# Self-attention prologue: the first pair's row maxima, early projections and low halves taken out of the main loop and spread over more PSUM banks and engines

A Trainium2 kernel in raw Bass, reviewed for correctness before it was run.

## The reference

~~~python
import numpy as np
import jax
import jax.numpy as jnp
def _softmax(x, axis=-1):
    return jax.nn.softmax(x, axis=axis)
def _gelu(x):
    return jax.nn.gelu(x, approximate=True)
def _silu(x):
    return jax.nn.silu(x)
def _sigmoid(x):
    return jax.nn.sigmoid(x)
def _layernorm(x, axis=-1, eps=1e-05):
    m = jnp.mean(x, axis=axis, keepdims=True)
    v = jnp.var(x, axis=axis, keepdims=True)
    return (x - m) / jnp.sqrt(v + eps)
def _scatter_add(tgt, idx, src, axis=0):
    return tgt.at[idx].add(src)
def _segment_sum(src, seg, n):
    return jax.ops.segment_sum(src, seg, n)
kernel_name = 'mk_pixart_seq_d1_seqx_r4_4d4d7d'
def setup_inputs(seed: int=0):
    np.random.seed(seed)
    _w = jnp.asarray
    def _rec_inputs():
        import jax
        import jax.numpy as jnp
        _rk = jax.random.key(seed)
        x = -0.0005207 + 1.001 * jax.random.normal(jax.random.fold_in(_rk, 1), (4, 1024, 256), jnp.float32)
        _lenS = 1024 - jax.random.randint(jax.random.fold_in(_rk, 7), (4,), 0, max(1, 1024 // 4) + 1, jnp.int32)
        _lenS2 = 77 - jax.random.randint(jax.random.fold_in(_rk, 8), (4,), 0, max(1, 77 // 4) + 1, jnp.int32)
        cond_1024 = 0.000887014 + 1.03683 * jax.random.normal(jax.random.fold_in(_rk, 11), (4, 256), jnp.float32)
        _ctx_768P = jax.random.normal(jax.random.fold_in(_rk, 12), (4, 16, 192), jnp.float32)
        _ctx_768c = jax.random.dirichlet(jax.random.fold_in(_rk, 512), 0.3 * jnp.ones((16,), jnp.float32), (4, 77))
        _ctx_768t = jnp.einsum('bsk,bkd->bsd', _ctx_768c, _ctx_768P)
        _ctx_768t = _ctx_768t * jax.lax.rsqrt(jnp.mean(jnp.square(_ctx_768t)) + 1e-12) * 0.953939
        ctx_768 = 0.000599585 + 1.00006 * (_ctx_768t + 0.3 * jax.random.normal(jax.random.fold_in(_rk, 612), (4, 77, 192), jnp.float32))
        return (x, cond_1024, ctx_768)
    x, cond_1024, ctx_768 = _rec_inputs()
    def _L0_xcond_setup():
        import jax, jax.numpy as jnp
        import numpy as np
        B, N, M = (2, 256, 128)
        D, H, DH = (256, 16, 64)
        MID = H * DH
        DC = 192
        MULT = 4
        EPS = 1e-05
        def _ln(x, w, b):
            mu = jnp.mean(x, -1, keepdims=True)
            var = jnp.mean((x - mu) ** 2, -1, keepdims=True)
            return (x - mu) * jax.lax.rsqrt(var + EPS) * w + b
        def _sincos(n, d):
            inv = 1.0 / 10000.0 ** (jnp.arange(0, d, 2, dtype=jnp.float32) / d)
            ang = jnp.arange(n, dtype=jnp.float32)[:, None] * inv[None, :]
            return (jnp.sin(ang), jnp.cos(ang))
        def _rope(x, sin, cos):
            s = sin[None, None]
            c = cos[None, None]
            xe = x[..., ::2]
            xo = x[..., 1::2]
            re = xe * c - xo * s
            ro = xe * s + xo * c
            return jnp.stack((re, ro), axis=-1).reshape(x.shape)
        def _heads(t):
            b, n, _ = t.shape
            return t.reshape(b, n, H, DH).transpose(0, 2, 1, 3)
        def _attn(xq, ctx, wq, wkv, wo, bo):
            q = _heads(xq @ wq)
            k, v = jnp.split(ctx @ wkv, 2, axis=-1)
            k = _heads(k)
            v = _heads(v)
            sq, cq = _sincos(q.shape[2], DH)
            sk, ck = _sincos(k.shape[2], DH)
            q = _rope(q, sq, cq)
            k = _rope(k, sk, ck)
            sim = jnp.einsum('bhnd,bhmd->bhnm', q, k) * DH ** (-0.5)
            a = jax.nn.softmax(sim, axis=-1)
            o = jnp.einsum('bhnm,bhmd->bhnd', a, v)
            o = o.transpose(0, 2, 1, 3).reshape(xq.shape[0], xq.shape[1], MID)
            return o @ wo + bo
        def _adaln(x, c, lw, lb, gw, gb, bw, bb):
            g = (c @ gw + gb)[:, None, :]
            bt = (c @ bw + bb)[:, None, :]
            return _ln(x, lw, lb) * (1.0 + g) + bt
        ks = jax.random.split(jax.random.key(seed), 24)
        s = 0.02
        inp = {'x': jax.random.normal(ks[0], (B, N, D), jnp.float32), 'cond': jax.random.normal(ks[1], (B, D), jnp.float32), 'context': jax.random.normal(ks[2], (B, M, DC), jnp.float32), 'ln1_w': jnp.ones((D,), jnp.float32), 'ln1_b': jnp.zeros((D,), jnp.float32), 'g1_w': jax.random.normal(ks[3], (D, D), jnp.float32) * s, 'g1_b': jnp.zeros((D,), jnp.float32), 'b1_w': jax.random.normal(ks[4], (D, D), jnp.float32) * s, 'b1_b': jnp.zeros((D,), jnp.float32), 'ln2_w': jnp.ones((D,), jnp.float32), 'ln2_b': jnp.zeros((D,), jnp.float32), 'g2_w': jax.random.normal(ks[5], (D, D), jnp.float32) * s, 'g2_b': jnp.zeros((D,), jnp.float32), 'b2_w': jax.random.normal(ks[6], (D, D), jnp.float32) * s, 'b2_b': jnp.zeros((D,), jnp.float32), 'sa_wq': jax.random.normal(ks[7], (D, MID), jnp.float32) * s, 'sa_wkv': jax.random.normal(ks[8], (D, 2 * MID), jnp.float32) * s, 'sa_wo': jax.random.normal(ks[9], (MID, D), jnp.float32) * s, 'sa_bo': jnp.zeros((D,), jnp.float32), 'ca_lnc_w': jnp.ones((DC,), jnp.float32), 'ca_lnc_b': jnp.zeros((DC,), jnp.float32), 'ca_wq': jax.random.normal(ks[10], (D, MID), jnp.float32) * s, 'ca_wkv': jax.random.normal(ks[11], (DC, 2 * MID), jnp.float32) * s, 'ca_wo': jax.random.normal(ks[12], (MID, D), jnp.float32) * s, 'ca_bo': jnp.zeros((D,), jnp.float32), 'ff_w1': jax.random.normal(ks[13], (D, MULT * D), jnp.float32) * s, 'ff_b1': jnp.zeros((MULT * D,), jnp.float32), 'ff_w2': jax.random.normal(ks[14], (MULT * D, D), jnp.float32) * s, 'ff_b2': jnp.zeros((D,), jnp.float32)}
        return inp
    _L0_xcond_all = _L0_xcond_setup()
    _L0_xcond_in = {k: v for k, v in _L0_xcond_all.items() if k in ('ln1_w', 'ln1_b', 'g1_w', 'g1_b', 'b1_w', 'b1_b', 'ln2_w', 'ln2_b', 'g2_w', 'g2_b', 'b2_w', 'b2_b', 'sa_wq', 'sa_wkv', 'sa_wo', 'sa_bo', 'ca_lnc_w', 'ca_lnc_b', 'ca_wq', 'ca_wkv', 'ca_wo', 'ca_bo', 'ff_w1', 'ff_b1', 'ff_w2', 'ff_b2')}
    del _L0_xcond_all
    return {'x': x, 'cond_1024': cond_1024, 'ctx_768': ctx_768, 'L0_xcond_ln1_w': _L0_xcond_in['ln1_w'], 'L0_xcond_ln1_b': _L0_xcond_in['ln1_b'], 'L0_xcond_g1_w': _L0_xcond_in['g1_w'], 'L0_xcond_g1_b': _L0_xcond_in['g1_b'], 'L0_xcond_b1_w': _L0_xcond_in['b1_w'], 'L0_xcond_b1_b': _L0_xcond_in['b1_b'], 'L0_xcond_ln2_w': _L0_xcond_in['ln2_w'], 'L0_xcond_ln2_b': _L0_xcond_in['ln2_b'], 'L0_xcond_g2_w': _L0_xcond_in['g2_w'], 'L0_xcond_g2_b': _L0_xcond_in['g2_b'], 'L0_xcond_b2_w': _L0_xcond_in['b2_w'], 'L0_xcond_b2_b': _L0_xcond_in['b2_b'], 'L0_xcond_sa_wq': _L0_xcond_in['sa_wq'], 'L0_xcond_sa_wkv': _L0_xcond_in['sa_wkv'], 'L0_xcond_sa_wo': _L0_xcond_in['sa_wo'], 'L0_xcond_sa_bo': _L0_xcond_in['sa_bo'], 'L0_xcond_ca_lnc_w': _L0_xcond_in['ca_lnc_w'], 'L0_xcond_ca_lnc_b': _L0_xcond_in['ca_lnc_b'], 'L0_xcond_ca_wq': _L0_xcond_in['ca_wq'], 'L0_xcond_ca_wkv': _L0_xcond_in['ca_wkv'], 'L0_xcond_ca_wo': _L0_xcond_in['ca_wo'], 'L0_xcond_ca_bo': _L0_xcond_in['ca_bo'], 'L0_xcond_ff_w1': _L0_xcond_in['ff_w1'], 'L0_xcond_ff_b1': _L0_xcond_in['ff_b1'], 'L0_xcond_ff_w2': _L0_xcond_in['ff_w2'], 'L0_xcond_ff_b2': _L0_xcond_in['ff_b2']}
def reference(x, cond_1024, ctx_768, L0_xcond_ln1_w, L0_xcond_ln1_b, L0_xcond_g1_w, L0_xcond_g1_b, L0_xcond_b1_w, L0_xcond_b1_b, L0_xcond_ln2_w, L0_xcond_ln2_b, L0_xcond_g2_w, L0_xcond_g2_b, L0_xcond_b2_w, L0_xcond_b2_b, L0_xcond_sa_wq, L0_xcond_sa_wkv, L0_xcond_sa_wo, L0_xcond_sa_bo, L0_xcond_ca_lnc_w, L0_xcond_ca_lnc_b, L0_xcond_ca_wq, L0_xcond_ca_wkv, L0_xcond_ca_wo, L0_xcond_ca_bo, L0_xcond_ff_w1, L0_xcond_ff_b1, L0_xcond_ff_w2, L0_xcond_ff_b2):
    import jax
    import jax.numpy as jnp
    def _L0_xcond_ref(x, cond, context, ln1_w, ln1_b, g1_w, g1_b, b1_w, b1_b, ln2_w, ln2_b, g2_w, g2_b, b2_w, b2_b, sa_wq, sa_wkv, sa_wo, sa_bo, ca_lnc_w, ca_lnc_b, ca_wq, ca_wkv, ca_wo, ca_bo, ff_w1, ff_b1, ff_w2, ff_b2):
        import jax, jax.numpy as jnp
        import numpy as np
        B, N, M = (2, 256, 128)
        D, H, DH = (256, 16, 64)
        MID = H * DH
        DC = 192
        MULT = 4
        EPS = 1e-05
        def _ln(x, w, b):
            mu = jnp.mean(x, -1, keepdims=True)
            var = jnp.mean((x - mu) ** 2, -1, keepdims=True)
            return (x - mu) * jax.lax.rsqrt(var + EPS) * w + b
        def _sincos(n, d):
            inv = 1.0 / 10000.0 ** (jnp.arange(0, d, 2, dtype=jnp.float32) / d)
            ang = jnp.arange(n, dtype=jnp.float32)[:, None] * inv[None, :]
            return (jnp.sin(ang), jnp.cos(ang))
        def _rope(x, sin, cos):
            s = sin[None, None]
            c = cos[None, None]
            xe = x[..., ::2]
            xo = x[..., 1::2]
            re = xe * c - xo * s
            ro = xe * s + xo * c
            return jnp.stack((re, ro), axis=-1).reshape(x.shape)
        def _heads(t):
            b, n, _ = t.shape
            return t.reshape(b, n, H, DH).transpose(0, 2, 1, 3)
        def _attn(xq, ctx, wq, wkv, wo, bo):
            q = _heads(xq @ wq)
            k, v = jnp.split(ctx @ wkv, 2, axis=-1)
            k = _heads(k)
            v = _heads(v)
            sq, cq = _sincos(q.shape[2], DH)
            sk, ck = _sincos(k.shape[2], DH)
            q = _rope(q, sq, cq)
            k = _rope(k, sk, ck)
            sim = jnp.einsum('bhnd,bhmd->bhnm', q, k) * DH ** (-0.5)
            a = jax.nn.softmax(sim, axis=-1)
            o = jnp.einsum('bhnm,bhmd->bhnd', a, v)
            o = o.transpose(0, 2, 1, 3).reshape(xq.shape[0], xq.shape[1], MID)
            return o @ wo + bo
        def _adaln(x, c, lw, lb, gw, gb, bw, bb):
            g = (c @ gw + gb)[:, None, :]
            bt = (c @ bw + bb)[:, None, :]
            return _ln(x, lw, lb) * (1.0 + g) + bt
        attn_in = _adaln(x, cond, ln1_w, ln1_b, g1_w, g1_b, b1_w, b1_b)
        x = _attn(attn_in, attn_in, sa_wq, sa_wkv, sa_wo, sa_bo) + x
        cross_in = _adaln(x, cond, ln1_w, ln1_b, g1_w, g1_b, b1_w, b1_b)
        ctx_n = _ln(context, ca_lnc_w, ca_lnc_b)
        x = _attn(cross_in, ctx_n, ca_wq, ca_wkv, ca_wo, ca_bo) + x
        ffn_in = _adaln(x, cond, ln2_w, ln2_b, g2_w, g2_b, b2_w, b2_b)
        h = jax.nn.gelu(ffn_in @ ff_w1 + ff_b1, approximate=False)
        x = h @ ff_w2 + ff_b2 + x
        return x
    x = _L0_xcond_ref(x, cond_1024, ctx_768, L0_xcond_ln1_w, L0_xcond_ln1_b, L0_xcond_g1_w, L0_xcond_g1_b, L0_xcond_b1_w, L0_xcond_b1_b, L0_xcond_ln2_w, L0_xcond_ln2_b, L0_xcond_g2_w, L0_xcond_g2_b, L0_xcond_b2_w, L0_xcond_b2_b, L0_xcond_sa_wq, L0_xcond_sa_wkv, L0_xcond_sa_wo, L0_xcond_sa_bo, L0_xcond_ca_lnc_w, L0_xcond_ca_lnc_b, L0_xcond_ca_wq, L0_xcond_ca_wkv, L0_xcond_ca_wo, L0_xcond_ca_bo, L0_xcond_ff_w1, L0_xcond_ff_b1, L0_xcond_ff_w2, L0_xcond_ff_b2)
    return x
_drawn_inputs = setup_inputs
def setup_inputs(seed=0):
    import zlib
    import numpy as np
    out = dict(_drawn_inputs(seed))
    spreads = {'L0_xcond_ln1_w': (1.0, 0.6),
     'L0_xcond_ln1_b': (0.0, 0.384),
     'L0_xcond_g1_b': (0.0, 0.8),
     'L0_xcond_b1_b': (0.0, 0.358),
     'L0_xcond_ln2_w': (1.0, 0.6),
     'L0_xcond_ln2_b': (0.0, 0.618),
     'L0_xcond_g2_b': (0.0, 0.694),
     'L0_xcond_b2_b': (0.0, 0.764),
     'L0_xcond_sa_bo': (0.0, 0.1),
     'L0_xcond_ca_lnc_w': (1.0, 0.6),
     'L0_xcond_ca_lnc_b': (0.0, 0.531),
     'L0_xcond_ca_bo': (0.0, 0.1),
     'L0_xcond_ff_b1': (0.0, 0.273),
     'L0_xcond_ff_b2': (0.0, 0.1)}
    factors = {'L0_xcond_g1_w': 7.962, 'L0_xcond_sa_wq': 8.0, 'L0_xcond_ca_wq': 8.0}
    for name, (base, spread) in spreads.items():
        noise = np.random.default_rng([zlib.crc32(name.encode()), seed]).standard_normal(out[name].shape)
        drawn = base * np.exp(spread * noise) if base else spread * noise
        out[name] = jnp.asarray(drawn.astype(out[name].dtype))
    for name, factor in factors.items():
        out[name] = (out[name] * factor).astype(out[name].dtype)
    return out
~~~

## The kernel before

This version passed the check below.

Parts that the change does not touch are left out, as marked.

~~~python
from contextlib import ExitStack
import numpy as np
import concourse.bass as bass
from concourse import mybir
F32 = mybir.dt.float32
F16 = mybir.dt.float16
ALU = mybir.AluOpType
ACT = mybir.ActivationFunctionType
AX_X = mybir.AxisListType.X
P = 128
B, N, D = 4, 1024, 256
M, DC = 77, 192
H, DH = 16, 64
MID = H * DH
HID = 4 * D
PAIRS = H // 2
TT = N // P
KD = D // P
KM = MID // P
HALF = N // 2
DH2 = 2 * DH
EPS = 1e-5
WS = 64.0
MS = 64.0
# ... lines 25 to 28 left out
def prepare(nc, tag, consts, x_src, cond, norm, weights, xT_hi, xT_lo, context=None):
    lnw, lnb, gw, gb, bw, bb = norm
    with ExitStack() as ctx:
        def sb(name, shape, dt=F32):
            return ctx.enter_context(nc.sbuf_tensor(f"{tag}_{name}", shape, dt))
        sems = []
        ctx.callback(clear_semaphores, nc, sems)
        def sem(name):
            sems.append(nc.alloc_semaphore(f"{tag}_{name}"))
# ... lines 38 to 56 left out
        ps_gate = ctx.enter_context(nc.psum_tensor(f"{tag}_gate", [P, 2, KD, B], F32))
        ps_t = [ctx.enter_context(nc.psum_tensor(f"{tag}_t{i}", [P, HALF], F32)) for i in range(4)]
# ... lines 59 to 73 left out
        VARIANCE, STEPS = 3, 8
        first_w = [0, 0] + [len(weights) * n // (B - 1) for n in range(1, B)]
        if context is not None:
# ... lines 77 to 84 left out
            ps_c = [ctx.enter_context(nc.psum_tensor(f"{tag}_c{k}", [P, HALF], F32)) for k in range(2)]
# ... lines 86 to 88 left out
        def _(sp):
# ... lines 90 to 92 left out
            for k in range(KD):
                sp.dma_start(condT[:, k, :], cond[:, k * P:(k + 1) * P].rearrange("b p -> p b"),
                             allow_slow_non_contiguous=True).then_inc(s_par, 16)
            for i, w in enumerate((gw, bw)):
                sp.dma_start(gates[:, i], w.rearrange("(k p) n -> p k n", p=P)).then_inc(s_par, 16)
            for i, v in enumerate((lnw, lnb, gb, bb)):
                sp.dma_start(cols[:, i, :], v.rearrange("(k p) -> p k", p=P),
                             allow_slow_non_contiguous=True).then_inc(s_par, 16)
            for b in range(1, B):
                sp.dma_start(xs[:, b], x_v[b]).then_inc(s_x[b], 16)
# ... lines 103 to 111 left out
        @block.gpsimd
        def _(pool):
            for b in range(B):
                for n in range(4):
                    k, h = n // 2, n % 2
                    pool.wait_ge(s_hi, 4 * b + n + 1)
                    pool.tensor_tensor(xT_lo[:, b, k, h * HALF:(h + 1) * HALF], xn[:, n, :],
                                       xT_hi[:, b, k, h * HALF:(h + 1) * HALF], ALU.subtract).then_inc(s_lo, 1)
        @block.scalar
        def _(act):
# ... lines 122 to 135 left out
            for b in range(B):
                if b + 2 < B:
                    deviations(b + 2)
                for n in range(4):
                    k, h = n // 2, n % 2
                    act.wait_ge(s_xn, 4 * b + n + 1)
                    act.activation(xT_hi[:, b, k, h * HALF:(h + 1) * HALF], xn[:, n, :], ACT.Copy).then_inc(s_hi, 1)
                if b + 2 < B:
                    normalise(b + 2)
# ... lines 145 to 153 left out
                for src, w_hi, _, n in ((*w, n) for n, w in enumerate(weights) if first_w[b] <= n < first_w[b + 1]):
                    rows = min(P, src.shape[0])
                    act.activation(w_hi[0:rows], staged[0:rows, n, :], ACT.Copy, scale=WS).then_inc(s_whi, 1)
        @block.tensor
        def _(pe):
# ... lines 159 to 183 left out
        def _(dve):
# ... lines 185 to 239 left out
            def weights_low(b):
                for n in range(first_w[b], first_w[b + 1]):
# ... lines 242 to 244 left out
                    dve.scalar_tensor_tensor(out=w_lo[0:rows], in0=staged[0:rows, n, :], scalar=WS,
                                             in1=w_hi[0:rows], op0=ALU.mult, op1=ALU.subtract).then_inc(s_wlo, 1)
            if context is not None:
                dve.memset(cT_hi[DC - P:P, :, 1, :], 0.0)
# ... lines 249 to 258 left out
            for b in range(B):
# ... lines 260 to 262 left out
                for n in range(4):
                    dve.wait_ge(s_tr, 4 * b + n + 1)
                    if b >= 1:
                        dve.wait_ge(s_lo, 4 * (b - 1) + n + 1)
                    dve.tensor_scalar(xn[:, n, :], ps_t[n][:, :], gam[:, n // 2, b:b + 1], bet[:, n // 2, b:b + 1],
                                      ALU.mult, ALU.add).then_inc(s_xn, 1)
# ... lines 269 to 275 left out
            if context is not None:
                for k, rows, src in c_parts:
                    dve.wait_ge(s_chi, k + 1)
                    dve.tensor_tensor(cT_lo[0:rows, :, k, :], src.rearrange("p (b m) -> p b m", m=M),
                                      cT_hi[0:rows, :, k, :], ALU.subtract).then_inc(s_clo, 1)
def pair_at(j):
    if isinstance(j, int):
        return j // PAIRS % B, bass.ds(j % PAIRS * P, P)
    return (j >> 3) & (B - 1), bass.ds((j & (PAIRS - 1)) * P, P)
def split_product(pe, out, k_tiles, lhs, rhs, lhs_at, rhs_at, start=True, stop=True):
    terms = [(k, a, b) for k in k_tiles for a, b in ((0, 0), (1, 0), (0, 1))]
    for i, (k, a, b) in enumerate(terms):
# ... lines 288 to 290 left out
def output_projection(pe, o_hi, o_lo, wo, ps_y, s_y, s_yr, b, s_ot, parts):
# ... lines 292 to 299 left out
    for t in range(4):
        if t == 0:
            pe.wait_ge(s_ot, 1 + parts * (KM * b + last) + 1)
        product(t, (last,), False, True).then_inc(s_y, 1)
    pe.wait_ge(s_ot, 1 + parts * KM * (b + 1))
    for t in range(4, TT):
        pe.wait_ge(s_yr, 1 + TT * b + t - 3)
        product(t, range(KM), True, True).then_inc(s_y, 1)
def self_attention(nc, consts, x_src, x_dst, bo, xT, wq, wk, wv, wo):
    NK = N // P
    G = B * PAIRS
    ropeC, ropeS, ones32 = consts["ropeC"], consts["ropeS"], consts["ones32"]
    K_AT, Q_AT = (0, 1), (4, 5)
    V_FIRST, V_SECOND = NK - 1, 2
    Y_AT = {1: (0,), 2: (1,), 3: (2, 3), 4: (4,), 5: (5,), 6: (6, 7)}
    with ExitStack() as ctx:
        def sb(name, shape, dt=F32):
            return ctx.enter_context(nc.sbuf_tensor(f"sa_{name}", shape, dt))
        def ps(name, shape):
            return ctx.enter_context(nc.psum_tensor(f"sa_{name}", shape, F32))
        def sem(name):
            return ctx.enter_context(nc.semaphore(f"sa_{name}"))
# ... lines 322 to 382 left out
        s_y = sem("s_y")
        s_yr = sem("s_yr")
        s_out = sem("s_out")
        block = ctx.enter_context(nc.Block())
        scratch = nc.dram_tensor("sa_scratch", (4, HALF), F32, kind="Internal").ap()
        x_v = x_src.rearrange("b (t p) d -> b p t d", p=P)
        y_v = x_dst.rearrange("b (t p) d -> b p t d", p=P)
        def half(c):
            return slice(c * HALF, (c + 1) * HALF)
        def rows(x):
            return slice(DH * x, DH * x + DH)
        def projected(j, i, c):
            return ps_s[c][:, half(i)] if j == 0 else turn[0]
        def v_bank(c):
            return turn[0] if c else ps_s[0][:, 0:HALF]
        def y_tiles(g, kt):
            if g < PAIRS or g >= G or g % PAIRS != 1:
                return []
            return [(g // PAIRS - 1, t) for t in Y_AT.get(kt, ())]
        def y_bank(b, t):
            if b < B - 1:
                return turn[0 if t in (2, 6) else 1][:, 0:D]
            places = [ps_s[0][:, 0:D], ps_s[0][:, HALF:HALF + D], ps_s[1][:, 0:D], ps_s[1][:, HALF:HALF + D],
                      turn[0][:, 0:D], turn[1][:, 0:D], ps_o[:, 0:D], ps_o[:, HALF:HALF + D]]
            return places[t]
        def order(kt):
            return (1, 0) if kt == 0 else (0, 1)
        def score_count(g, kt, c):
            return 2 * NK * g + 2 * kt + order(kt).index(c) + 1
        def late_norm(g):
            return g >= PAIRS and g % PAIRS == 1
        @block.sync
        def _(sp):
            def swap(j, i):
                sp.wait_ge(s_kq_r[i], 2 * j + 2)
                sp.dma_start(swp[0:P:2, i, :], raw[1:P:2, i, :]).then_inc(s_swap[i], 16)
                sp.dma_start(swp[1:P:2, i, :], raw[0:P:2, i, :]).then_inc(s_swap[i], 16)
            def line(j):
                sp.wait_ge(s_mt_r, j + 1)
                for x in range(2):
                    sp.dma_start(m_line[DH * x:DH * x + 1, :], m_rows[TT * x:TT * x + TT, :]).then_inc(s_line, 16)
# ... lines 424 to 437 left out
            sp.dma_start(bo_row[:, 0, :], bo.partition_broadcast(P)).then_inc(s_bo, 16)
            sp.dma_start(ident[:], consts["identity"]).then_inc(s_bo, 16)
            sp.dma_start(xr[:], x_v[0]).then_inc(s_x, 16)
            for i in range(2):
# ... lines 442 to 462 left out
            gather_sums(G - 1)
            spread_inverses(G - 1)
            for t in range(TT):
                sp.wait_ge(s_yr, TT * (B - 1) + t + 1)
                sp.dma_start(y_v[B - 1][:, t, :], xr[:, t, :]).then_inc(s_out, 16)
            sp.wait_ge(s_out, 16 * (B - 1 + TT))
            for i in range(2):
                sp.wait_ge(s_swap[i], 32 * G)
            sp.wait_ge(s_line, 32 * G)
            sp.wait_ge(s_inv, 64 * G)
        @block.gpsimd
        def _(pool):
            pool.wait_ge(s_bo, 32)
            for g in range(G):
                if 3 <= g % PAIRS < 5:
                    b, h = g // PAIRS, slice(g % PAIRS * 4 - 12, g % PAIRS * 4 - 8)
                    pool.wait_ge(s_x, 16 * (b + 1))
                    pool.tensor_tensor(xr[:, h, :], xr[:, h, :], bo_row[:].broadcast_to([P, TT // 2, D]),
                                       ALU.add).then_inc(s_xb, 1)
        @block.tensor
        def _(pe):
            def project(j, i, c):
                b, pair = j // PAIRS, j % PAIRS
                cols = slice(pair * P, (pair + 1) * P)
                split_product(pe, projected(j, i, c), range(KD), (wk, wq)[i], xT, lambda k: (slice(None), k, cols),
                              lambda k: (slice(None), b, k, half(c))).then_inc(s_kq[i], 1)
            def project_v(j, c):
                b, pair = j // PAIRS, j % PAIRS
                cols = slice(pair * P, (pair + 1) * P)
                for q in range(4):
                    ks = slice((4 * c + q) * P, (4 * c + q + 1) * P)
                    ins = split_product(pe, v_bank(c)[:, q * P:(q + 1) * P], range(KD), xT, wv,
                                        lambda k, ks=ks: (slice(None), b, k, ks),
                                        lambda k: (slice(None), k, cols))
                ins.then_inc(s_v, 1)
            def differences(j, t):
                for x in range(2):
                    ins = pe.matmul(turn[x], hi[rows(x), j % 3, 1, t * P:(t + 1) * P], kd[rows(x), j % 2, :],
                                    start=True, stop=True)
                ins.then_inc(s_diff, 1)
            def bases(j, t):
                pe.wait_ge(s_rise, TT * j + t + 1)
                for x in range(2):
                    ins = pe.matmul(turn[x], hi[rows(x), j % 3, 1, t * P:(t + 1) * P], hi[rows(x), j % 3, 0, 0:HALF],
                                    start=True, stop=True)
                ins.then_inc(s_base, 1)
            def scores(g, kt, c, shifted=True):
                if kt >= 1:
                    pe.wait_ge(s_p, score_count(g, kt - 1, c))
                elif c == 0:
                    pe.wait_ge(s_v_r, 2 * g + 1)
                elif g >= 1:
                    pe.wait_ge(s_p, score_count(g - 1, NK - 1, c))
                ks, s = slice(kt * P, (kt + 1) * P), g % 3
                for n, (k, q) in enumerate(((hi, hi), (hi, lo), (lo, hi))):
                    for x in range(2):
                        pe.matmul(ps_s[c][:, half(x)], k[rows(x), s, 0, ks], q[rows(x), s, 1, half(c)],
                                  start=(n == 0), stop=False)
                if shifted:
                    shift(c)
            def shift(c):
                for x in range(2):
                    ins = pe.matmul(ps_s[c][:, half(x)], m_ones[rows(x), :], m_line[rows(x), half(c)],
                                    start=False, stop=True)
                ins.then_inc(s_st, 1)
            def values(g, kt, c):
                pe.wait_ge(s_p, score_count(g, kt, c))
                if kt == 0 and g >= 1:
                    pe.wait_ge(s_oev, 2 * (g - 1) + c + 1)
                if kt == 0:
                    pe.wait_ge(s_v_r, 2 * g + 1)
                if kt == NK // 2:
                    pe.wait_ge(s_v_r, 2 * g + 2)
                for x in range(2):
                    ins = pe.matmul(ps_o[rows(x), half(c)], v_pair[:, kt, rows(x)],
# ... lines 538 to 545 left out
                        ins = pe.matmul(turn[1][32 * n:32 * n + 32, :], ones32[:, 0:32], acc[:, c, half(x)],
                                        start=True, stop=True)
                ins.then_inc(s_sum, 1)
            def output(b, t, ks, start, stop):
                ts = slice(t * P, (t + 1) * P)
                return split_product(pe, y_bank(b, t), ks, (o_hi, o_lo), wo, lambda k: (slice(None), k, ts),
                                     lambda k: (slice(None), k, slice(None)), start, stop)
            def maxima_free(j, t, n):
                pe.wait_ge(s_max, 2 * TT * j + 2 * t + n)
            for i in range(2):
                for c in range(2):
                    project(0, i, c)
            for c in range(2):
                if c == 1:
                    pe.wait_ge(s_kq_r[1], 3)
                project(1, 1, c)
            pe.wait_ge(s_init, 3)
            pe.wait_ge(s_bo, 32)
            for g in range(-1, G):
                j = g + 1
                for kt in range(NK):
                    if j < G:
                        if kt == 0:
                            pe.wait_ge(s_kd, j + 1)
                            pe.wait_ge(s_hi[0], j + 1)
                            pe.wait_ge(s_hi[1], j + 1)
                            if g == -1:
                                pe.wait_ge(s_kq_r[1], 4)
                            else:
                                pe.wait_ge(s_mt_r, g + 1)
                        else:
                            maxima_free(j, kt - 1, 2)
                            if kt - 1 in K_AT and g + 2 < G:
                                pe.wait_ge(s_kq_r[0], 2 * (g + 2) + K_AT.index(kt - 1) + 1)
                            if kt - 1 in Q_AT and g + 3 < G:
                                pe.wait_ge(s_kq_r[1], 2 * (g + 3) + Q_AT.index(kt - 1) + 1)
                            if kt - 1 == V_SECOND and g >= 0:
                                pe.wait_ge(s_v_r, 2 * g + 2)
                            if kt == 1 and g >= 1:
                                pe.wait_ge(s_sum_r, g)
                            for b, t in y_tiles(g, kt - 1):
                                pe.wait_ge(s_yr, TT * b + t + 1)
                        differences(j, kt)
                    if g >= 0:
                        if kt == 0:
                            pe.wait_ge(s_lo[0], g + 1)
                            pe.wait_ge(s_lo[1], g + 1)
                        for c in order(kt):
                            scores(g, kt, c, shifted=(kt > 0))
# ... lines 595 to 613 left out
                            maxima_free(j, kt, 2)
                        totals(g - 1)
                    for b, t in y_tiles(g, kt):
                        maxima_free(j, kt, 2)
                        if t == 0:
                            pe.wait_ge(s_ot, 2 * PAIRS * (b + 1))
                        output(b, t, range(KM), True, True).then_inc(s_y, 1)
                    if last[0] >= 0:
                        values(*last, 1)
                    if kt == V_FIRST and j < G:
                        maxima_free(j, kt, 2)
                        pe.transpose(turn[1][0:2 * TT, 0:P], mx[:, j % 2, :], ident[:, :]).then_inc(s_mt, 1)
                        if g >= 0:
                            pe.wait_ge(s_p, score_count(g, kt, 0))
                        project_v(j, 0)
            for c in range(2):
                values(G - 1, NK - 1, c)
            totals(G - 1)
            last = KM - 1
            pe.wait_ge(s_ot, 2 * (G - 1))
            pe.wait_ge(s_p, 2 * NK * G)
            for t in range(TT):
                if t == 5:
                    pe.wait_ge(s_sum_r, G)
                if t == 6:
                    pe.wait_ge(s_oev, 2 * G)
                output(B - 1, t, range(last), True, False)
            for t in range(TT):
                pe.wait_ge(s_ot, 2 * (G - 1) + 1 + t // 4)
                output(B - 1, t, (last,), False, True).then_inc(s_y, 1)
        @block.scalar
        def _(act):
            def evacuate_kq(j, i, c):
                act.wait_ge(s_kq[i], 2 * j + c + 1)
                if j >= 1:
                    act.wait_ge(s_lo[i], j)
                act.activation(raw[:, i, half(c)], projected(j, i, c), ACT.Copy,
                               scale=1.0 / WS).then_inc(s_kq_r[i], 1)
            def evacuate_v(j, c):
                act.wait_ge(s_v, 2 * j + c + 1)
                act.activation(v_pair[:, 4 * c:4 * c + 4, :], v_bank(c).rearrange("p (a b) -> p a b", b=P),
                               ACT.Copy, scale=1.0 / WS).then_inc(s_v_r, 1)
            def high(j, i):
                act.wait_ge(s_rot[i], j + 1)
                act.activation(hi[:, j % 3, i, :], raw[:, i, :], ACT.Copy).then_inc(s_hi[i], 1)
            def rises(j, t):
                act.wait_ge(s_diff, TT * j + t + 1)
                act.activation(rise[:], ps_t[:], ACT.Relu).then_inc(s_rise, 1)
            def row(j):
                act.wait_ge(s_mt, j + 1)
                act.activation(m_rows[:], turn[1][0:2 * TT, 0:P], ACT.Copy, scale=-1.0 / MS).then_inc(s_mt_r, 1)
            def exponentials(g, kt, c):
                act.wait_ge(s_st, score_count(g, kt, c))
                if NK * g + kt >= 2:
                    gp, kp = (g, kt - 2) if kt >= 2 else (g - 1, kt + NK - 2)
                    act.wait_ge(s_pv, 2 * NK * gp + 2 * kp + c + 1)
                    act.wait_ge(s_acc[c], (NK - 1) * gp + max(1, kp))
                act.activation(probs[:, kt % 2, c, :], ps_s[c][:, :], ACT.Exp,
                               scale=float(DH) ** -0.5).then_inc(s_p, 1)
            def evacuate_o(g, c):
                act.wait_ge(s_pv, 2 * NK * (g + 1) - 1 + c)
                if g >= 1:
                    act.wait_ge(s_ot, 2 * (g - 1) + c + 1)
                act.activation(o_pair[:, half(c)], ps_o[:, half(c)], ACT.Copy).then_inc(s_oev, 1)
            def evacuate_sums(g):
                act.wait_ge(s_sum, g + 1)
                if g >= 1:
                    act.wait_ge(s_few, 64 * g)
                act.activation(sums[:], turn[1], ACT.Copy).then_inc(s_sum_r, 1)
            for i in range(2):
                for c in range(2):
                    evacuate_kq(0, i, c)
            high(0, 0)
            high(0, 1)
            for c in range(2):
                evacuate_kq(1, 1, c)
            for g in range(-1, G):
                j = g + 1
                for kt in range(NK):
                    if j < G:
                        rises(j, kt)
                    if g >= 0:
                        for c in order(kt):
                            exponentials(g, kt, c)
                    if kt == 0 and g >= 1:
                        evacuate_o(g - 1, 0)
                    if kt == 1 and g + 2 < G:
                        high(g + 2, 1)
                    if kt == 5 and g + 2 < G:
# ... lines 703 to 719 left out
        def _(dve):
            def multiply(j, i):
                dve.wait_ge(s_swap[i], 32 * (j + 1))
                dve.tensor_tensor(raw[:, i, :], raw[:, i, :], ropeC[:, :], ALU.mult).then_inc(s_mul[i], 1)
                dve.tensor_tensor(swp[:, i, :], swp[:, i, :], ropeS[:, :], ALU.mult).then_inc(s_mul[i], 1)
            def rotated(j, i):
                dve.wait_ge(s_mul[i], 2 * (j + 1))
                dve.tensor_tensor(raw[:, i, :], raw[:, i, :], swp[:, i, :], ALU.add).then_inc(s_rot[i], 1)
                if i == 0:
                    dve.wait_ge(s_rot[0], j + 1)
                    dve.tensor_tensor(kd[:, j % 2, :], raw[:, 0, HALF:N], raw[:, 0, 0:HALF],
                                      ALU.subtract).then_inc(s_kd, 1)
            def low(j, i):
                dve.wait_ge(s_hi[i], j + 1)
                dve.tensor_tensor(lo[:, j % 3, i, :], raw[:, i, :], hi[:, j % 3, i, :],
                                  ALU.subtract).then_inc(s_lo[i], 1)
            def maxima(j, t):
                dve.wait_ge(s_base, TT * j + t + 1)
                for x in range(2):
                    at = x * TT + t
                    dve.tensor_tensor_reduce(out=rise[:, half(x)], in0=turn[x], in1=rise[:, half(x)], scale=1.0,
                                             scalar=-3.0e38, op0=ALU.add, op1=ALU.max,
                                             accum_out=mx[:, j % 2, at:at + 1]).then_inc(s_max, 1)
            def add_probs(g, kt, c):
                dve.wait_ge(s_p, 2 * NK * g + 2 * kt + c + 1)
                if kt == 1:
                    before = probs[:, 0, c, :]
                    if g >= 1:
                        dve.wait_ge(s_sum, g)
                else:
                    before = acc[:, c, :]
                    dve.wait_ge(s_acc[c], (NK - 1) * g + kt - 1)
                dve.tensor_tensor(acc[:, c, :], before, probs[:, kt % 2, c, :], ALU.add).then_inc(s_acc[c], 1)
            def reciprocals(g):
                dve.wait_ge(s_few, 64 * (g + 1))
# ... lines 755 to 760 left out
            def split_output(g, c):
# ... lines 762 to 765 left out
                dve.tensor_tensor(o_lo[:, g % PAIRS, cs], o_pair[:, cs], o_hi[:, g % PAIRS, cs],
                                  ALU.subtract).then_inc(s_ot, 1)
            def residual(b, t):
                dve.wait_ge(s_y, TT * b + t + 1)
                dve.scalar_tensor_tensor(out=xr[:, t, :], in0=y_bank(b, t), scalar=1.0 / WS, in1=xr[:, t, :],
                                         op0=ALU.mult, op1=ALU.add).then_inc(s_yr, 1)
            dve.memset(m_line[:], 0.0).then_inc(s_init, 1)
            dve.memset(m_ones[:], 0.0).then_inc(s_init, 1)
            dve.wait_ge(s_init, 2)
            for x in range(2):
                ins = dve.memset(m_ones[DH * x:DH * x + 1, :], MS)
            ins.then_inc(s_init, 1)
            for i in range(2):
                multiply(0, i)
                rotated(0, i)
            for i in range(2):
                low(0, i)
            multiply(1, 1)
            rotated(1, 1)
            for g in range(-1, G):
                j = g + 1
                for kt in range(NK):
                    if j < G:
                        maxima(j, kt)
                    if g >= 0 and kt >= 1:
                        for c in range(2):
                            add_probs(g, kt, c)
                    if kt == 0 and g >= 0 and g + 2 < G:
                        multiply(g + 2, 1)
                        rotated(g + 2, 1)
                    if kt == 1 and g + 2 < G:
                        low(g + 2, 1)
# ... lines 798 to 827 left out
def project_context(nc, consts, cT, wk, wv, k_hh, k_lo, v_all):
    ropeC, ropeS = consts["ropeC"], consts["ropeS"]
    PH = PAIRS // 2
    with ExitStack() as ctx:
        def sb(name, shape, dt=F32):
            return ctx.enter_context(nc.sbuf_tensor(f"cv_{name}", shape, dt))
        sems = []
        ctx.callback(clear_semaphores, nc, sems)
        def sem(name):
            sems.append(nc.alloc_semaphore(f"cv_{name}"))
# ... lines 838 to 843 left out
        banks = [ctx.enter_context(nc.psum_tensor(f"cv_bank{i}", [P, HALF], F32)) for i in range(8)]
# ... lines 845 to 855 left out
        block = ctx.enter_context(nc.Block())
        def half(n):
            return slice(n * PH, (n + 1) * PH)
        @block.sync
        def _(sp):
            for n in range(2):
                sp.wait_ge(s_k_r, PH * (n + 1))
                sp.dma_start(swp[0:P:2, half(n)], raw[1:P:2, half(n)]).then_inc(s_swap[n], 16)
                sp.dma_start(swp[1:P:2, half(n)], raw[0:P:2, half(n)]).then_inc(s_swap[n], 16)
            for n in range(2):
                sp.wait_ge(s_hi, n + 1)
                for x in range(2):
                    for dst in (k_hh[0:DH], k_hh[DH:P]):
                        sp.dma_start(dst[:, half(n), x], hi[DH * x:DH * x + DH, half(n)]).then_inc(s_stack, 16)
                sp.wait_ge(s_lo, n + 1)
                for x in range(2):
                    sp.dma_start(k_lo[:, half(n), x], lo[DH * x:DH * x + DH, half(n)]).then_inc(s_stack, 16)
            sp.wait_ge(s_stack, 16 * 12)
        @block.tensor
# ... lines 875 to 885 left out
        def _(act):
            for pair in range(PAIRS):
                act.wait_ge(s_k_w, pair + 1)
                act.activation(raw[:, pair], banks[pair][:, 0:B * M].rearrange("p (b m) -> p b m", m=M), ACT.Copy,
                               scale=1.0 / WS).then_inc(s_k_r, 1)
            for n in range(2 * B):
                act.wait_ge(s_v_w, n + 1)
                act.activation(v_all[:, n // 2, n % 2 * HALF:(n % 2 + 1) * HALF], banks[n][0:M, :], ACT.Copy,
                               scale=1.0 / WS).then_inc(s_v_r, 1)
                if n in (1, 5):
                    i = n // 4
                    act.wait_ge(s_rot, i + 1)
                    act.activation(hi[:, half(i)], rot[:, half(i)], ACT.Copy).then_inc(s_hi, 1)
        @block.vector
        def _(dve):
# ... lines 901 to 904 left out
            for n in range(2):
                dve.wait_ge(s_k_r, PH * (n + 1))
                dve.tensor_tensor(rows(rot, n), rows(raw, n), table(ropeC), ALU.mult).then_inc(s_cos, 1)
            for n in range(2):
                dve.wait_ge(s_swap[n], 32)
# ... lines 910 to 913 left out
            for n in range(2):
                dve.wait_ge(s_hi, n + 1)
                dve.tensor_tensor(rows(lo, n), rows(rot, n), rows(hi, n), ALU.subtract).then_inc(s_lo, 1)
def cross_attention(nc, consts, x_src, x_dst, bo, xT, k_hh, k_lo, v_all, wq, wo):
    ropeC, ropeS = consts["ropeC"], consts["ropeS"]
    with ExitStack() as ctx:
        def sb(name, shape, dt=F32):
            return ctx.enter_context(nc.sbuf_tensor(f"ca_{name}", shape, dt))
        def ps(name, shape):
            return ctx.enter_context(nc.psum_tensor(f"ca_{name}", shape, F32))
        def sem(name):
            return ctx.enter_context(nc.semaphore(f"ca_{name}"))
# ... lines 926 to 981 left out
        def _(sp):
            def swap(j, par):
                sp.wait_ge(s_q_r, 2 * j + 2)
                sp.dma_start(swp[0:P:2, par, :], raw[1:P:2, par, :]).then_inc(s_swap[par], 16)
                sp.dma_start(swp[1:P:2, par, :], raw[0:P:2, par, :]).then_inc(s_swap[par], 16)
            def stack(j, par):
                sp.wait_ge(s_hi, j + 1)
                for x in range(2):
                    sp.dma_start(q_hl[0:DH, par, x, :], hi[DH * x:DH * x + DH, :]).then_inc(s_stack[par], 16)
                sp.wait_ge(s_lo, j + 1)
                for x in range(2):
                    sp.dma_start(q_hl[DH:P, par, x, :], lo[DH * x:DH * x + DH, :]).then_inc(s_stack[par], 16)
            sp.dma_start(bo_row[:, 0, :], bo.partition_broadcast(P)).then_inc(s_bo, 16)
            sp.dma_start(ident[:], consts["identity"]).then_inc(s_ident, 16)
            swap(0, 0)
            swap(1, 1)
# ... lines 998 to 1015 left out
        @block.gpsimd
        def _(pool):
            def rotate(j, par, used=None):
                if used is not None:
                    pool.wait_ge(s_lo, used)
                pool.wait_ge(s_q_r, 2 * j + 2)
                pool.tensor_tensor(rot[:, par, :], raw[:, par, :], ropeC[:, :], ALU.mult).then_inc(s_cos, 1)
                pool.wait_ge(s_swap[par], 32 * (j >> 1) + 32)
                pool.tensor_tensor(swp[:, par, :], swp[:, par, :], ropeS[:, :], ALU.mult).then_inc(s_sin, 1)
            def normalise(j, par):
                pool.wait_ge(s_inv, 2 * j + 2)
                pool.tensor_tensor(e[:, par, 1], e[:, par, 1],
                                   inv[:, par, 1, :].rearrange("p (t a) -> p t a", a=1).broadcast_to([P, TT, M]),
                                   ALU.mult).then_inc(s_prob1, 1)
            def pick_values(j, par):
                b, cols = pair_at(j)
                pool.tensor_copy(v_pair[:, par, :], v_all[:, b, cols]).then_inc(s_v, 1)
            rotate(0, 0)
            rotate(1, 1)
            rotate(2, 0, 1)
            pick_values(0, 0)
            pool.wait_ge(s_bo, 16)
            with pool.Fori(0, B) as b:
                with pool.Fori(0, PAIRS // 2) as pp:
                    for par in range(2):
                        g = b * PAIRS + pp * 2 + par
                        normalise(g, par)
                        pool.wait_ge(s_pv, 1 + g)
                        pick_values(g + 1, 1 - par)
                        rotate(g + 3, 1 - par, g + 2)
                pool.wait_ge(s_x, 16 * b + 16)
                pool.tensor_tensor(xr[:], xr[:], bo_row[:].broadcast_to([P, TT, D]), ALU.add).then_inc(s_xb, 1)
        @block.tensor
        def _(pe):
            def project(j, c):
                b, cols = pair_at(j)
                split_product(pe, ps_turn[c][:, :], range(KD), wq, xT, lambda k: (slice(None), k, cols),
                              lambda k: (slice(None), b, k, slice(c * HALF, (c + 1) * HALF))).then_inc(s_q_w, 1)
            def scores(j, par, x):
                b, pair = (j >> 3) & (B - 1), j & (PAIRS - 1)
# ... lines 1056 to 1224 left out
def feed_forward(nc, tag, x_src, x_dst, b1, b2, xT, w1, w2):
    with ExitStack() as ctx:
        def sb(name, shape, dt=F32):
            return ctx.enter_context(nc.sbuf_tensor(f"{tag}_{name}", shape, dt))
        def sem(name):
            return ctx.enter_context(nc.semaphore(f"{tag}_{name}"))
# ... lines 1231 to 1236 left out
        ps_h = [ctx.enter_context(nc.psum_tensor(f"{tag}_ps_h{i}", [P, N], F32)) for i in range(2)]
        ps_y = [ctx.enter_context(nc.psum_tensor(f"{tag}_ps_y{i}", [P, HALF], F32)) for i in range(4)]
# ... lines 1239 to 1315 left out
def load_constants(nc, consts, cosines, sines):
    with ExitStack() as ctx:
        ident = ctx.enter_context(nc.sbuf_tensor("const_ident", [P, P], F32))
        s_load = ctx.enter_context(nc.semaphore("const_load"))
        s_made = ctx.enter_context(nc.semaphore("const_made"))
# ... lines 1321 to 1332 left out
def program(nc, a, identity, cosines, sines, out):
    with ExitStack() as top:
        def keep(name, shape, dt=F32):
            return top.enter_context(nc.sbuf_tensor(name, shape, dt))
        consts = {"identity": identity, "ident16": keep("ident16", [P, P], F16),
                  "ropeC": keep("ropeC", [P, N]), "ropeS": keep("ropeS", [P, N]), "ones32": keep("ones32", [P, DH])}
        x1 = nc.dram_tensor("x_after_self", (B, N, D), F32, kind="Internal").ap()
        x2 = nc.dram_tensor("x_after_cross", (B, N, D), F32, kind="Internal").ap()
# ... lines 1341 to 1351 left out
        def split_pair(ctx, name, k, width):
            return tuple(ctx.enter_context(nc.sbuf_tensor(f"{name}_{part}", [P, k, width], F16)) for part in ("hi", "lo"))
        norm1 = [a[n] for n in ("ln1_w", "ln1_b", "g1_w", "g1_b", "b1_w", "b1_b")]
        norm2 = [a[n] for n in ("ln2_w", "ln2_b", "g2_w", "g2_b", "b2_w", "b2_b")]
        for tag, src in (("sa", a["x"]), ("ca", x1)):
            with ExitStack() as ctx:
# ... lines 1358 to 1365 left out
                else:
                    cT = tuple(ctx.enter_context(nc.sbuf_tensor(f"cT_{part}", [P, B, KD, M], F16))
# ... lines 1368 to 1370 left out
                    k_hh, k_lo = (ctx.enter_context(nc.sbuf_tensor(n, [rows, PAIRS, 2, B, M], F16))
                                  for n, rows in (("k_hh", P), ("k_lo", DH)))
                    v_all = ctx.enter_context(nc.sbuf_tensor("v_all", [M, B, MID], F32))
# ... lines 1374 to 1387 left out
def kernel(**inputs):
# ... lines 1389 to 1394 left out
    aps = {name: nc.dram_tensor(f"in_{name}", v.shape, mybir.dt.from_np(v.dtype), kind="ExternalInput").ap()
           for name, v in arrays.items()}
    out = nc.dram_tensor("out_x", (B, N, D), F32, kind="ExternalOutput").ap()
# ... lines 1398 to 1402 left out
~~~

## The change

The change replaces the `g = -1` trip of the self-attention loop with an explicit prologue on TensorE, ScalarE and VectorE. In the prologue the row-maximum work for pair 0 alternates between `ps_t` and the still idle `ps_s[1]`, with `probs[:, 0, 0, :]` as a second `rise` buffer, so differences, ReLU, bases and maxima of neighbouring tiles overlap. The early K and Q projections go through `ps_s[0]`, and GpSimd computes the two low halves of pair 0. The loop then starts at `g = 0` with pair 0 ready and pairs 1 and 2 already projected as far as the old trip left them.

~~~diff
--- before.py
+++ after.py
@@ -391,11 +391,19 @@
             return slice(c * HALF, (c + 1) * HALF)
         def rows(x):
             return slice(DH * x, DH * x + DH)
         def projected(j, i, c):
-            return ps_s[c][:, half(i)] if j == 0 else turn[0]
-        def v_bank(c):
-            return turn[0] if c else ps_s[0][:, 0:HALF]
+            if j == 0:
+                return ps_s[c][:, half(i)]
+            if (j, i) in ((1, 1), (1, 0), (2, 1)):
+                return ps_s[0][:, half(c)]
+            return turn[0]
+        def v_bank(j, c):
+            return turn[0] if c or j == 0 else ps_s[0][:, 0:HALF]
+        def max_banks(j, t):
+            return ps_s[1][:, :] if j == 0 and t % 2 else ps_t[:, :]
+        def rise_of(j, t):
+            return probs[:, 0, 0, :] if j == 0 and t % 2 else rise[:, :]
         def y_tiles(g, kt):
             if g < PAIRS or g >= G or g % PAIRS != 1:
                 return []
             return [(g // PAIRS - 1, t) for t in Y_AT.get(kt, ())]
@@ -471,8 +479,11 @@
             sp.wait_ge(s_line, 32 * G)
             sp.wait_ge(s_inv, 64 * G)
         @block.gpsimd
         def _(pool):
+            for i in (1, 0):
+                pool.wait_ge(s_hi[i], 1)
+                pool.tensor_tensor(lo[:, 0, i, :], raw[:, i, :], hi[:, 0, i, :], ALU.subtract).then_inc(s_lo[i], 1)
             pool.wait_ge(s_bo, 32)
             for g in range(G):
                 if 3 <= g % PAIRS < 5:
                     b, h = g // PAIRS, slice(g % PAIRS * 4 - 12, g % PAIRS * 4 - 8)
@@ -490,28 +501,30 @@
                 b, pair = j // PAIRS, j % PAIRS
                 cols = slice(pair * P, (pair + 1) * P)
                 for q in range(4):
                     ks = slice((4 * c + q) * P, (4 * c + q + 1) * P)
-                    ins = split_product(pe, v_bank(c)[:, q * P:(q + 1) * P], range(KD), xT, wv,
+                    ins = split_product(pe, v_bank(j, c)[:, q * P:(q + 1) * P], range(KD), xT, wv,
                                         lambda k, ks=ks: (slice(None), b, k, ks),
                                         lambda k: (slice(None), k, cols))
                 ins.then_inc(s_v, 1)
             def differences(j, t):
                 for x in range(2):
-                    ins = pe.matmul(turn[x], hi[rows(x), j % 3, 1, t * P:(t + 1) * P], kd[rows(x), j % 2, :],
-                                    start=True, stop=True)
+                    ins = pe.matmul(max_banks(j, t)[:, half(x)], hi[rows(x), j % 3, 1, t * P:(t + 1) * P],
+                                    kd[rows(x), j % 2, :], start=True, stop=True)
                 ins.then_inc(s_diff, 1)
             def bases(j, t):
                 pe.wait_ge(s_rise, TT * j + t + 1)
                 for x in range(2):
-                    ins = pe.matmul(turn[x], hi[rows(x), j % 3, 1, t * P:(t + 1) * P], hi[rows(x), j % 3, 0, 0:HALF],
-                                    start=True, stop=True)
+                    ins = pe.matmul(max_banks(j, t)[:, half(x)], hi[rows(x), j % 3, 1, t * P:(t + 1) * P],
+                                    hi[rows(x), j % 3, 0, 0:HALF], start=True, stop=True)
                 ins.then_inc(s_base, 1)
             def scores(g, kt, c, shifted=True):
                 if kt >= 1:
                     pe.wait_ge(s_p, score_count(g, kt - 1, c))
                 elif c == 0:
                     pe.wait_ge(s_v_r, 2 * g + 1)
+                    if g == 0:
+                        pe.wait_ge(s_kq_r[1], 6)
                 elif g >= 1:
                     pe.wait_ge(s_p, score_count(g - 1, NK - 1, c))
                 ks, s = slice(kt * P, (kt + 1) * P), g % 3
                 for n, (k, q) in enumerate(((hi, hi), (hi, lo), (lo, hi))):
@@ -554,26 +567,47 @@
                 pe.wait_ge(s_max, 2 * TT * j + 2 * t + n)
             for i in range(2):
                 for c in range(2):
                     project(0, i, c)
+            pe.wait_ge(s_kq_r[0], 1)
+            pe.wait_ge(s_kq_r[1], 1)
             for c in range(2):
-                if c == 1:
-                    pe.wait_ge(s_kq_r[1], 3)
                 project(1, 1, c)
             pe.wait_ge(s_init, 3)
             pe.wait_ge(s_bo, 32)
-            for g in range(-1, G):
+            pe.wait_ge(s_kd, 1)
+            for i in range(2):
+                pe.wait_ge(s_hi[i], 1)
+            differences(0, 0)
+            pe.wait_ge(s_kq_r[0], 2)
+            pe.wait_ge(s_kq_r[1], 2)
+            differences(0, 1)
+            for t in range(TT):
+                bases(0, t)
+                if t + 2 < TT:
+                    maxima_free(0, t, 2)
+                    differences(0, t + 2)
+                if t == 3:
+                    pe.wait_ge(s_kq_r[1], 4)
+                    for c in range(2):
+                        project(1, 0, c)
+            maxima_free(0, TT - 1, 2)
+            pe.transpose(turn[1][0:2 * TT, 0:P], mx[:, 0, :], ident[:, :]).then_inc(s_mt, 1)
+            project_v(0, 0)
+            pe.wait_ge(s_kq_r[0], 4)
+            for c in range(2):
+                project(2, 1, c)
+            for g in range(G):
                 j = g + 1
                 for kt in range(NK):
                     if j < G:
                         if kt == 0:
                             pe.wait_ge(s_kd, j + 1)
                             pe.wait_ge(s_hi[0], j + 1)
                             pe.wait_ge(s_hi[1], j + 1)
-                            if g == -1:
-                                pe.wait_ge(s_kq_r[1], 4)
-                            else:
-                                pe.wait_ge(s_mt_r, g + 1)
+                            pe.wait_ge(s_mt_r, g + 1)
+                            if g == 0:
+                                pe.wait_ge(s_v_r, 1)
                         else:
                             maxima_free(j, kt - 1, 2)
                             if kt - 1 in K_AT and g + 2 < G:
                                 pe.wait_ge(s_kq_r[0], 2 * (g + 2) + K_AT.index(kt - 1) + 1)
@@ -622,10 +656,9 @@
                         values(*last, 1)
                     if kt == V_FIRST and j < G:
                         maxima_free(j, kt, 2)
                         pe.transpose(turn[1][0:2 * TT, 0:P], mx[:, j % 2, :], ident[:, :]).then_inc(s_mt, 1)
-                        if g >= 0:
-                            pe.wait_ge(s_p, score_count(g, kt, 0))
+                        pe.wait_ge(s_p, score_count(g, kt, 0))
                         project_v(j, 0)
             for c in range(2):
                 values(G - 1, NK - 1, c)
             totals(G - 1)
@@ -650,16 +683,16 @@
                 act.activation(raw[:, i, half(c)], projected(j, i, c), ACT.Copy,
                                scale=1.0 / WS).then_inc(s_kq_r[i], 1)
             def evacuate_v(j, c):
                 act.wait_ge(s_v, 2 * j + c + 1)
-                act.activation(v_pair[:, 4 * c:4 * c + 4, :], v_bank(c).rearrange("p (a b) -> p a b", b=P),
+                act.activation(v_pair[:, 4 * c:4 * c + 4, :], v_bank(j, c).rearrange("p (a b) -> p a b", b=P),
                                ACT.Copy, scale=1.0 / WS).then_inc(s_v_r, 1)
             def high(j, i):
                 act.wait_ge(s_rot[i], j + 1)
                 act.activation(hi[:, j % 3, i, :], raw[:, i, :], ACT.Copy).then_inc(s_hi[i], 1)
             def rises(j, t):
                 act.wait_ge(s_diff, TT * j + t + 1)
-                act.activation(rise[:], ps_t[:], ACT.Relu).then_inc(s_rise, 1)
+                act.activation(rise_of(j, t), max_banks(j, t), ACT.Relu).then_inc(s_rise, 1)
             def row(j):
                 act.wait_ge(s_mt, j + 1)
                 act.activation(m_rows[:], turn[1][0:2 * TT, 0:P], ACT.Copy, scale=-1.0 / MS).then_inc(s_mt_r, 1)
             def exponentials(g, kt, c):
@@ -684,11 +717,25 @@
                 for c in range(2):
                     evacuate_kq(0, i, c)
             high(0, 0)
             high(0, 1)
+            rises(0, 0)
+            rises(0, 1)
             for c in range(2):
                 evacuate_kq(1, 1, c)
-            for g in range(-1, G):
+            for t in range(2, TT):
+                rises(0, t)
+                if t == 4:
+                    for c in range(2):
+                        evacuate_kq(1, 0, c)
+                if t == 6:
+                    high(1, 1)
+            row(0)
+            evacuate_v(0, 0)
+            high(1, 0)
+            for c in range(2):
+                evacuate_kq(2, 1, c)
+            for g in range(G):
                 j = g + 1
                 for kt in range(NK):
                     if j < G:
                         rises(j, kt)
@@ -736,9 +783,10 @@
             def maxima(j, t):
                 dve.wait_ge(s_base, TT * j + t + 1)
                 for x in range(2):
                     at = x * TT + t
-                    dve.tensor_tensor_reduce(out=rise[:, half(x)], in0=turn[x], in1=rise[:, half(x)], scale=1.0,
+                    larger = rise_of(j, t)[:, half(x)]
+                    dve.tensor_tensor_reduce(out=larger, in0=max_banks(j, t)[:, half(x)], in1=larger, scale=1.0,
                                              scalar=-3.0e38, op0=ALU.add, op1=ALU.max,
                                              accum_out=mx[:, j % 2, at:at + 1]).then_inc(s_max, 1)
             def add_probs(g, kt, c):
                 dve.wait_ge(s_p, 2 * NK * g + 2 * kt + c + 1)
@@ -777,13 +825,19 @@
             ins.then_inc(s_init, 1)
             for i in range(2):
                 multiply(0, i)
                 rotated(0, i)
-            for i in range(2):
-                low(0, i)
-            multiply(1, 1)
-            rotated(1, 1)
-            for g in range(-1, G):
+            for t in range(TT):
+                maxima(0, t)
+                if t == 4:
+                    multiply(1, 1)
+                    rotated(1, 1)
+                if t == 6:
+                    multiply(1, 0)
+                    rotated(1, 0)
+            low(1, 1)
+            low(1, 0)
+            for g in range(G):
                 j = g + 1
                 for kt in range(NK):
                     if j < G:
                         maxima(j, kt)
~~~

## The check

The check is the build for the chip, then a run in the instruction-level simulator with its race detector on. The run must end, and the outputs must be finite and agree with the reference within bounds. The ways it can end:

A. it passes
B. a data race: two accesses to the same memory (SBUF, PSUM or DRAM) that nothing orders, a PSUM bank conflict among them
C. a semaphore race: a wait that different increments can meet, or an increment or clear that is not ordered with a wait and can change what the wait sees
D. deadlock or hang: instructions wait on each other for ever, whether the build finds the cycle, the simulator stops, or the run times out
E. NaN or inf turns up in an output or on the way
F. wrong values: finite, but they differ from the reference by more than the check allows
G. a read of memory that was never written or still holds another tile's data, or an access out of bounds
H. the build refuses the kernel: no space, an operand or instruction that the hardware rules do not allow, or a check of the builder such as low-precision accumulation
I. the chip stops the program with an error

## The review, before the run

The riskiest part is PSUM and SBUF reuse in the prologue, so each bank was followed in TensorE order.

**`ps_s[0]`.** It holds `project(0,0,0)` and `project(0,1,0)`. `project(1,1,c)` overwrites both halves after `s_kq_r[0] >= 1` and `s_kq_r[1] >= 1`, which are exactly those two evacuations. `project(1,0,c)` waits `s_kq_r[1] >= 4`, and `project(2,1,c)` waits `s_kq_r[0] >= 4`. `scores(0,0,0)` has the added `pe.wait_ge(s_kq_r[1], 6)`. Every reuse is covered.

**`ps_s[1]`.** `differences(0,1)` follows `s_kq_r[0] >= 2` and `s_kq_r[1] >= 2`. Later odd tiles follow `maxima_free(0, t, 2)`. `scores(0,0,1)` has no wait of its own, but TensorE has already passed `maxima_free(0, TT - 1, 2)`, which is `s_max >= 16`.

**`ps_t`.** The transpose into `turn[1]` and `project_v(0,0)` into `turn[0]` also follow `s_max >= 16`. `differences(1,0)` waits `s_mt_r >= 1` and the new `s_v_r >= 1`, so both halves are drained. `v_bank(j, c)` and `projected` are used alike by producer and evacuator.

**`rise` and `probs[:, 0, 0, :]`.** `rises(0, t+2)` waits for `differences(0, t+2)`, which TensorE issues after `s_max >= 2t+2`. The old contents are therefore consumed. `exponentials(0,0,0)` overwrites the borrowed slice only after `s_st`, which TensorE raises after `s_max >= 16`.

**`raw`, the least trusted place.** Formerly `low(0,0)` ran on VectorE behind the `kd` subtraction, so `s_lo[0]` also covered that read of `raw[:, 0]`. GpSimd now raises `s_lo[0]`. The overwrite in `evacuate_kq(1,0,c)` also waits `s_kq[0] >= 3`. TensorE issues that projection after `pe.wait_ge(s_kd, 1)`, so `kd` is finished by transitivity. For `raw[:, 1]`, `s_lo[1] >= 1` covers GpSimd, and `s_rot[1]` through `high(0,1)` covers VectorE and the swap DMAs.

**Two incrementers of `s_lo`.** VectorE's increment to 2 comes from `low(1,i)`. That needs `high(1,i)`, the rotation, the swap and `evacuate_kq(1,i,·)`, and the last of these waited for GpSimd's increment. The order is fixed, so a wait for 1 always means pair 0.

**Counts.** `s_diff`, `s_rise` and `s_base` advance in tile order to 8, and `s_max` reaches 16. After the prologue `s_kq_r` is 4 for K and 6 for Q, and `s_v_r` is 1. At `g = 0` the loop's waits continue at 5 and 6 for K, and 7 and 8 for Q. `s_kd`, `s_rot` and `s_hi` reach 2, matching the waits for `j = 1`.

**Deadlock.**
- ScalarE evacuates `(1,1)` after `rises(0,1)`, before TensorE needs it at `t == 3`.
- It evacuates `(1,0)` after `rises(0,4)`. TensorE reaches that projection needing only rise 3 and maximum 3.
- VectorE's `multiply(1,1)` after tile 4 needs only the first of these, and `multiply(1,0)` after tile 6 only the second.
- `high(1,1)` after `rises(0,6)` needs VectorE to have passed tile 4 only.
- The sync queue's loop is not shown, but it is unchanged. K of pair 1 still comes before both `s_mt_r` and Q of pair 2. Q of pair 2 now follows `s_mt_r`, yet neither blocks the other, so either order of `line(0)` and `swap(2,1)` ends.

**Shapes and dtypes.** `probs[:, 0, 0, :]` spans N columns, as the exponentials show. Slicing a returned view was already done on `v_bank`. GpSimd touches SBUF only, and `prepare` already runs the same fp32 minus fp16 subtraction on it. No allocation is added.

**Numerics.** The arithmetic is unchanged. The dtype of `probs` is not shown; a narrower one would only move the softmax shift slightly.

**Remaining doubt.** The middle of the loops is not visible, and a carry there that depended on `g = -1` could be missed.

Chances: A 87%, B 5%, C 2%, D 3%, E 0.5%, F 1%, G 0.5%, H 1%, I 0%.
Forecast: A

## The result

The version passed the check. It also gave the right result on a Trainium2 chip.

## Which parts matter

Each of these was run through the same check:

- the change without its part at lines 514 to 560 (from `elif g >= 1:`) of the kernel before: failed with a data race ("PsumBankConflict: PSUM bank conflict (core 0): Activation READ(sa_ps_s0) and the earlier PE WRITE(sa_ps_s0) both use PSUM bank 0, partitions 0-31, and nothing orders them: the earlier instruction is PE instruction #97 and engine Activation is only synchronized with PE instructions through #78. Two engines may not access one 2048-byte PSUM bank within the same 32-partition quadrant at the same time, reads included and whether or not their bytes overlap (here partitions 0-127 on PE and 0-127 on Activation): the bank is one single-ported RAM per partition a")
- the change without its part at lines 564 to 627 (from `for g in range(-1, G):`) of the kernel before: deadlocked ("DeadlockException: Deadlock detected! / simulate(): machine quiescent with 45 timeline(s) still parked — deadlock: /   core 0 I-1295: parked on SemWait { wait: SyncWait { sync_type: semaphore, id: 104, ant_name: Some("sa_s_x"), wait_mode: sem_ge_imm, wait_value: Some(32), wait_reg: None }, receive_overhead_ns: 35 }")

## Why

The change moves producers and consumers on four engines at once, so each bank needs a wait that matches the new order. Two runs with a part left out show two of these places.

**`ps_s[0]`, first reuse.** `project(0,0,0)` and `project(0,1,0)` fill its halves, then `project(1,1,c)` overwrites them. The added `pe.wait_ge(s_kq_r[0], 1)` and `pe.wait_ge(s_kq_r[1], 1)` hold TensorE until `evacuate_kq(0,0,0)` and `evacuate_kq(0,1,0)` have read them.

The run without lines 514 to 560 drops both waits and reports a bank conflict on `sa_ps_s0`. One projection is two k-tiles times three terms, so six matmuls. If #78 is the last matmul of `project(0,0,0)`, three more projections end at #96, and #97 is the first matmul of `project(1,1,0)`. That fits the difference of 19 between the two numbers, counting one number per matmul. The Activation read is then `evacuate_kq(0,0,0)`.

**`ps_s[0]`, later reuses.**
- `project(1,0,c)` follows `s_kq_r[1] >= 4`.
- `project(2,1,c)` follows `s_kq_r[0] >= 4`.
- `scores(0,0,0)` follows the added `pe.wait_ge(s_kq_r[1], 6)`. ScalarE raises `s_v_r` to 1 and `s_hi[0]` to 2 before `evacuate_kq(2,1,c)`, so neither covers that read. The same run drops this wait too, but its report concerns the earlier place; dropping this wait alone was not run.

**TensorE order against ScalarE order.** ScalarE runs `rises(0, 0)` and `rises(0, 1)` before `evacuate_kq(1, 1, c)`. TensorE therefore has to issue `differences(0, 0)` and `differences(0, 1)` before anything that needs those evacuations. The new prologue asks for `s_kq_r[1] >= 4` only at `t == 3`.

The run without lines 564 to 627 restores TensorE's `g = -1` trip. There, at `kt == 0`, `pe.wait_ge(s_kq_r[1], 4)` stands before `differences(0, 0)`. On ScalarE, `rises(0, 0)` stands before the two evacuations that would raise the count from 2 to 4. TensorE waits for ScalarE's evacuations, and ScalarE waits in `rises(0, 0)` for `s_diff >= 1`, which TensorE would raise next. The printed wait, `sa_s_x` for 32, matches GpSimd's at `g = 11`, the first `b = 1` trip that adds `bo_row`. By this reading it is one of 45 parked timelines and not the cause.

By the same order, the deleted `pe.wait_ge(s_kq_r[1], 3)` could not have stayed between `project(1,1,0)` and `project(1,1,1)`: the third increment is behind `rises(0, 0)`. The first run restores that line, but the conflict is what it reported; keeping the line alone was not run.

**`ps_t` and `ps_s[1]`.** `differences(0, t + 2)` follows `maxima_free(0, t, 2)`, so both the bank and the matching `rise_of` buffer are consumed. The transpose, `project_v(0, 0)` and `scores(0,0,1)` follow `s_max >= 16`. V of pair 0 now sits in `turn[0]`, and the added `pe.wait_ge(s_v_r, 1)` holds `differences(1, 0)` until it is evacuated. The existing wait for `s_hi[0] >= 2` points the same way, since ScalarE issues `high(1, 0)` behind `evacuate_v(0, 0)`; whether it would suffice alone was not run.

**`raw[:, 0]`.** GpSimd now raises `s_lo[0]` for pair 0, no longer VectorE behind the `kd` subtraction. `evacuate_kq(1,0,c)` needs `s_kq[0] >= 3`, which TensorE raises after `pe.wait_ge(s_kd, 1)`.

The evidence does not isolate the other waits, and it does not show the sync queue's loop body or the dtype of `probs`.

## On a chip

The Trainium skill's page "PSUM — Partial Sum Buffer" says the hardware does not arbitrate bank collisions and that colliding reads can return wrong data, so on a chip every cross-engine bank reuse has to be ordered, by its own wait or through others. This version also gave the right result on a Trainium2 chip, which shows no wrong values in that run; the timing of the overlapped prologue on a chip is shown by nothing here.

## The review in hindsight

The forecast was right. The deciding step was following each bank in TensorE order and naming the evacuation behind each count, above all "`project(1,1,c)` overwrites both halves after `s_kq_r[0] >= 1` and `s_kq_r[1] >= 1`". The run without those waits reported a conflict on that bank, and its instruction numbers fit that overwrite.

The deadlock bullet "ScalarE evacuates `(1,1)` after `rises(0,1)`, before TensorE needs it at `t == 3`" names the order that the second run broke. The review did not add that the waits for 3 and for 4 had become impossible at their old places with ScalarE's new order. That would have explained why the parts must change together, but it did not affect the result.

The place given the least trust, `raw`, was closed by a correct transitive argument through `s_kd` and `s_kq[0]`. No run isolates it. The sync queue was argued from lines that are left out, and the review said they were not shown.

## What to carry to other kernels

When a loop's first trip becomes a hand-written prologue, list for each PSUM bank the last reader of its old contents and the wait that the next writer makes on that reader. The run without the two early `s_kq_r` waits ended in a bank conflict. When one engine's order changes, also check every old wait on the other engines against it: the old TensorE trip waited for evacuations that the new ScalarE order places behind TensorE's own next matmul, and the program deadlocked. The wait printed in a deadlock message may belong to a bystander, so look for the cycle in code order.
